# A change to a kernel

A Trainium2 kernel in raw Bass. Each change is traced through the code before it is run; then its result is given, and at the end why.

## The inputs

The reference program's inputs, by name, type and shape:

~~~text
x: float32 [30000, 128]
src: int32 [30000]
dst: int32 [30000]
node_vec1: float32 [30000, 1]
L0_gnn_W_fc: float32 [128, 128]
L0_gnn_gamma: float32 [128]
L0_gnn_beta: float32 [128]
L1_gnn_W1: float32 [256, 128]
L1_gnn_b1: float32 [128]
L1_gnn_W2: float32 [128, 1]
L1_gnn_b2: float32 [1]
L1_gnn_gamma: float32 [128]
L1_gnn_beta: float32 [128]
~~~

## The kernel

This version passes the check below. Lines that stand in the diff are not repeated here, as marked.

~~~python
from contextlib import ExitStack
import concourse.bass as bass
from concourse import mybir
F32 = mybir.dt.float32
BF16 = mybir.dt.bfloat16
I32 = mybir.dt.int32
ALU = mybir.AluOpType
ACT = mybir.ActivationFunctionType
P = 128
EPS = 1e-5
N_CONSTS = 12
BN_STEPS = 7
BANK_PAIR = [0, 2, 4, 6, 2]
ACT_NORM_FROM = 3
BIG = 1.6e38
PEELED = 2
ROWS = 125
TPC = 4
CHUNK = ROWS * TPC
ESLOTS = 3
NPART = 120
TPN = 5
# ... lines 23 to 34 stand in the diff
    N, D = x.shape
    E = src.shape[0]
    assert N == E and D == P and E % (CHUNK * ESLOTS) == 0
    EC = E // CHUNK
    ET = E // ROWS
    PER_PART = N // NPART
    NCH = PER_PART // TPN
    EROWS = E // NPART
    HALVES = EROWS // ROWS
    assert HALVES == 2 and NCH % NSLOTS == 0 and PER_PART * NPART == N
    keep_dram = nc.dram_tensor("keep_scratch", (E,), BF16, kind="Internal").ap()
    gate_dram = nc.dram_tensor("gate_scratch", (E,), BF16, kind="Internal").ap()
    hout_dram = nc.dram_tensor("hout_scratch", (N, D), F32, kind="Internal").ap()
    x1_dram = nc.dram_tensor("x1_scratch", (N, D), F32, kind="Internal").ap()
    agg_dram = nc.dram_tensor("agg_scratch", (N, D), F32, kind="Internal").ap()
    def node_chunk(table, c):
        return table.rearrange("(p j) f -> p j f", p=NPART)[:, bass.ds(c * TPN, TPN), :]
    with ExitStack() as ctx:
        def sb(name, shape, dt=F32):
            return ctx.enter_context(nc.sbuf_tensor(name, shape, dt))
        def sem(name):
# ... lines 56 to 63 stand in the diff
            at, views = 0, []
            for n in sizes:
                views.append(arena[:, at:at + n])
                at += n
            assert at <= ARENA, at
            return views
        SRC, DST, END = range(3)
        idx_all = sb("idx_all", [P, EC + ESLOTS, 3, TPC], I32)
        idx_now = sb("idx_now", [P, ESLOTS, 3, TPC], I32)
        ident = sb("ident", [P, P])
        w_fc_sb = sb("w_fc_sb", [P, P])
        w_fcT = sb("w_fcT", [P, P])
        w1_sb = sb("w1_sb", [P, 2, P])
        w2_col = sb("w2_col", [P, 1])
# ... lines 78 to 96 stand in the diff
        rows_y = [v.rearrange("p (t f) -> p t f", f=D) for v in V[6:9]]
        xsT, xdT, zsT, e_t, delta = V[9:14]
        gmax = V[14:17]
        c_t, ex_t = V[17:19]
        den, num, y_t = V[19:22], V[22:25], V[25]
        hid, att_w = V[12], V[13]
        msg = V[17]
        aggT = V[19:22]
# ... lines 105 to 120 stand in the diff
        shifted = sem("shifted")
        ident_zero = sem("ident_zero")
        ident_ready = sem("ident_ready")
        small = sem("small")
        tables = sem("tables")
        idx_turned = sem("idx_turned")
# ... lines 127 to 133 stand in the diff
                gathered=sems(f"gathered{n}_", ESLOTS), gates=sems(f"gates{n}_", ESLOTS),
                scattered=sems(f"scattered{n}_", ESLOTS), staged=sem(f"staged{n}"),
                turned=sem(f"turned{n}"), copied=sem(f"copied{n}"), product=sem(f"product{n}"),
                zs_copied=sem(f"zs_copied{n}"), weight=sem(f"weight{n}"), y_turned=sem(f"y_turned{n}"),
                y_rows=sem(f"y_rows{n}"), y_ready=sem(f"y_ready{n}"), logit=sem(f"logit{n}"))
        L0, L1 = edge_sems(0), edge_sems(1)
        e_ready, carry_ready, gmax_ready, delta_ready = (sem(s) for s in ("e_ready", "carry_ready", "gmax_ready", "delta_ready"))
        act_step, exps_ready, w_ready, den_ready, num_ready = (sem(s) for s in ("act_step", "exps_ready", "w_ready", "den_ready", "num_ready"))
        rec_ready, ln_small = sem("rec_ready"), sem("ln_small")
        msg_ready = sem("msg_ready")
# ... lines 144 to 157 stand in the diff
            loads = [(src_i, src.rearrange("(p j) -> p j", p=NPART)),
                     (dst_i, dst.rearrange("(p j) -> p j", p=NPART)),
                     (w_fc_sb[:, :], w_fc), (w1_sb[:, :, :], w1.rearrange("(a k) h -> k a h", a=2)),
                     (w2_col[:, :], w2), (b1_col, col(b1)), (b2_col, b2.partition_broadcast(P)),
                     (g0_col, col(gamma0)), (be0_col, col(beta0)),
                     (g1_row[:, :], gamma1.partition_broadcast(NPART)),
                     (be1_row[:, :], beta1.partition_broadcast(NPART)),
                     (snorm_sb[:, :], snorm.rearrange("(p j) o -> p (j o)", p=NPART))]
            assert len(loads) == N_CONSTS
            for to, fr in loads:
                sp.dma_start(to, fr).then_inc(consts, 16)
            sp.wait_ge(minus_one, 1)
            last = (NPART - 1) * EROWS
            sp.dma_start(nxt_i[0:NPART - 1, :], dst[1:last + 1].rearrange("(p j) -> p j", j=EROWS)).then_inc(shifted, 16)
            sp.dma_start(nxt_i[NPART - 1:NPART, 0:EROWS - 1], dst[last + 1:E].rearrange("(p j) -> p j", p=1)).then_inc(shifted, 16)
            sp.dma_start(prv_i[0:1, 1:EROWS], dst[0:EROWS - 1].rearrange("(p j) -> p j", p=1)).then_inc(shifted, 16)
            sp.dma_start(prv_i[1:NPART, :], dst[EROWS - 1:E - 1].rearrange("(p j) -> p j", j=EROWS)).then_inc(shifted, 16)
# ... lines 175 to 219 stand in the diff
        def _(pool):
            pool.memset(nxt_i, -1)
            pool.memset(prv_i, -1).then_inc(minus_one, 1)
            pool.memset(zeros, 0.0).then_inc(zeros_ready, 1)
            pool.memset(ident[:, :], 0.0).then_inc(ident_zero, 1)
            pool.wait_ge(ident_zero, 1)
            pool.affine_select(out=ident[:, :], in_=ident[:, :], compare_op=ALU.not_equal, fill=1.0, base=0,
                               pattern=[[-1, P]], channel_multiplier=1).then_inc(ident_ready, 1)
            def gather(L, table, k, u, i):
                if later(k, ESLOTS):
                    pool.wait_ge(L["turned"], k - ESLOTS + 1)
                    pool.nop(nofuse=True)
                if later(k, 2 * ESLOTS):
                    pool.wait_ge(L["scattered"][u], (i - 1) * 16 * TPC)
                pool.tensor_copy(idx_now[0:ROWS, u, :, :],
                                 idx_all[0:ROWS, bass.ds(k, 1), :, :].rearrange("r o n t -> r (o n) t")).then_inc(L["staged"], 1)
                pool.wait_ge(L["staged"], k + 1)
                pool.nop(nofuse=True)
                for t in range(TPC):
                    for n, rows in ((SRC, rows_s), (DST, rows_d)):
                        pool.indirect_dma_start(
                            out=rows[u][0:ROWS, t, :], out_offset=None, in_=table,
                            in_offset=bass.IndirectOffsetOnAxis(ap=idx_now[0:ROWS, u, n, t:t + 1], axis=0),
                        ).then_inc(L["gathered"][u], 16)
            def scatter(L, table, k, u):
                pool.wait_ge(L["y_rows"], k + 1)
                pool.nop(nofuse=True)
                for t in range(TPC):
                    pool.indirect_dma_start(
# ... lines 249 to 257 stand in the diff
                    for u in range(ESLOTS):
                        gather(L, table, i * ESLOTS + u, u, i)
                        scatter(L, result, i * ESLOTS + u - ESLOTS, u)
                for u in range(ESLOTS):
                    pool.wait_ge(L["scattered"][u], (EC // ESLOTS - 1) * 16 * TPC)
                    pool.tensor_copy(idx_now[0:ROWS, u, END, :], idx_all[0:ROWS, EC + u, END, :]).then_inc(L["staged"], 1)
                    pool.wait_ge(L["staged"], EC + u + 1)
# ... lines 265 to 274 stand in the diff
            pe.wait_ge(consts, 16 * N_CONSTS)
            pe.wait_ge(tables, 3)
            for n, tab in enumerate((src_f, dst_f, end_f)):
                for h in range(HALVES):
                    mm = pe.transpose(banks[n][0:ROWS, h * NPART:(h + 1) * NPART],
                                      tab[:, h * ROWS:(h + 1) * ROWS], ident[0:NPART, 0:NPART])
                mm.then_inc(idx_turned, 1)
            pe.transpose(banks[3][:, 0:P], w_fc_sb[:, :], ident[:, :]).then_inc(idx_turned, 1)
            def turn(L, k, u, i):
                pe.wait_ge(L["gathered"][u], (i + 1) * 32 * TPC)
                if later(k, 1):
                    pe.wait_ge(L["copied"], k)
                for bank, rows in ((0, rows_s), (1, rows_d)):
                    for t in range(TPC):
                        mm = pe.transpose(banks[bank][:, t * ROWS:(t + 1) * ROWS], rows[u][0:ROWS, t, :], ident[0:ROWS, 0:ROWS])
                mm.then_inc(L["turned"], 1)
            def turn_back(L, k, ys):
                pe.wait_ge(L["y_ready"], k + 1)
                if later(k, 1):
                    pe.wait_ge(L["y_rows"], k)
                for t in range(TPC):
                    mm = pe.transpose(banks[4][0:ROWS, t * D:(t + 1) * D], ys[:, t * ROWS:(t + 1) * ROWS], ident[:, :])
                mm.then_inc(L["y_turned"], 1)
            def step0(k, u, i):
                turn(L0, k, u, i)
                pe.wait_ge(L0["copied"], k + 1)
                if later(k, 1):
                    pe.wait_ge(L0["zs_copied"], k)
                    pe.wait_ge(e_ready, k)
                pe.matmul(banks[2][:, 0:CHUNK], w_fcT[:, :], xsT, start=True, stop=True)
                pe.matmul(banks[3][:, 0:CHUNK], w_fcT[:, :], xdT, start=True, stop=True).then_inc(L0["product"], 1)
# ... lines 306 to 328 stand in the diff
                if later(k, 1):
                    pe.wait_ge(L1["zs_copied"], k)
                pe.matmul(banks[2][:, 0:CHUNK], w1_sb[:, 0, :], xsT, start=True, stop=False)
                pe.matmul(banks[2][:, 0:CHUNK], w1_sb[:, 1, :], xdT, start=False, stop=True).then_inc(L1["product"], 1)
                if later(k, 1):
                    turn_back(L1, k - 1, aggT[(u - 1) % ESLOTS])
                pe.wait_ge(L1["zs_copied"], k + 1)
# ... lines 336 to 346 stand in the diff
                    act.wait_ge(free, k + 1 - lag)
                act.copy(xsT, banks[0][:, 0:CHUNK])
                act.copy(xdT, banks[1][:, 0:CHUNK]).then_inc(L["copied"], 1)
            def copy_rows(L, k, u, i):
                act.wait_ge(L["y_turned"], k + 1)
                if later(k, ESLOTS):
                    act.wait_ge(L["scattered"][u], i * 16 * TPC)
                act.copy(rows_y[u][0:ROWS], banks[4][0:ROWS, :].rearrange("p (t f) -> p t f", f=D)).then_inc(L["y_rows"], 1)
            def step0(k, u, i):
                copy_in(L0, k, L0["product"], 1)
                act.wait_ge(L0["product"], k + 1)
                if later(k, 1):
                    act.wait_ge(w_ready, k)
                act.copy(zsT, banks[2][:, 0:CHUNK]).then_inc(L0["zs_copied"], 1)
                if later(k, 1):
                    copy_rows(L0, k - 1, (u - 1) % ESLOTS, i if u else i - 1)
                act.wait_ge(delta_ready, k + 1)
                if later(k, 1):
                    act.wait_ge(num_ready, k)
                act.activation(c_t, delta, ACT.Relu).then_inc(act_step, 1)
                act.activation(ex_t, delta, ACT.Relu, scale=-1.0).then_inc(act_step, 1)
# ... lines 368 to 395 stand in the diff
                copy_in(L1, k, msg_ready, 1)
                act.wait_ge(L1["product"], k + 1)
                if later(k, 1):
                    act.wait_ge(L1["logit"], k)
                act.activation(hid, banks[2][:, 0:CHUNK], ACT.Relu, bias=b1_col).then_inc(L1["zs_copied"], 1)
                if later(k, 1):
                    copy_rows(L1, k - 1, (u - 1) % ESLOTS, i if u else i - 1)
                act.wait_ge(L1["logit"], k + 1)
                if later(k, 1):
# ... lines 405 to 420 stand in the diff
            dve.memset(eps_col, EPS)
            dve.memset(eps_n[:, :], EPS)
            dve.wait_ge(consts, 16 * N_CONSTS)
            dve.wait_ge(shifted, 64)
            dve.tensor_copy(src_f, src_i).then_inc(tables, 1)
            dve.tensor_copy(dst_f, dst_i).then_inc(tables, 1)
            dve.tensor_tensor(same_f, dst_i, nxt_i, ALU.is_equal).then_inc(small, 1)
            dve.wait_ge(small, 1)
            dve.wait_ge(tables, 2)
            dve.scalar_tensor_tensor(out=end_f, in0=same_f, scalar=float(N), in1=dst_f, op0=ALU.mult, op1=ALU.add).then_inc(tables, 1)
            dve.tensor_tensor(keep_b, dst_i, prv_i, ALU.is_equal).then_inc(tables, 1)
            dve.tensor_scalar(gate_b, same_f, 2 * BIG, -BIG, ALU.mult, ALU.add).then_inc(tables, 1)
            dve.tensor_copy(w2_wide[:, :], w2_col[:, 0:1].to_broadcast([P, P])).then_inc(tables, 1)
            for n, first in ((SRC, 0), (DST, 0), (END, ESLOTS)):
                dve.wait_ge(idx_turned, n + 1)
                for h in range(HALVES):
                    last = dve.tensor_copy(idx_all[0:ROWS, first:first + EC, n, h::HALVES],
                                           banks[n][0:ROWS, h * NPART:(h + 1) * NPART].rearrange("r (k t) -> r k t", k=EC))
                last.then_inc(idx_ready, 1)
            dve.wait_ge(idx_turned, 4)
            dve.tensor_copy(w_fcT[:, :], banks[3][:, 0:P]).then_inc(idx_ready, 1)
            dve.wait_ge(gates_stored, 32)
            dve.wait_ge(idx_ready, 4)
            dve.memset(gmax[0][:, 0:1], -BIG).then_inc(carry_ready, 1)
            def step0(k, u, i):
                dve.wait_ge(L0["zs_copied"], k + 1)
                dve.tensor_tensor(e_t, banks[3][:, 0:CHUNK], zsT, ALU.mult).then_inc(e_ready, 1)
                prev = gmax[(u - 1) % ESLOTS]
                first = not later(k, 1)
                if not first:
                    dve.wait_ge(gmax_ready, k)
                    dve.tensor_copy(gmax[u][:, 0:1], prev[:, CHUNK:CHUNK + 1]).then_inc(carry_ready, 1)
                dve.wait_ge(e_ready, k + 1)
                dve.wait_ge(L0["gates"][u], loads_done(i))
                dve.tensor_tensor_scan(gmax[u][:, 1:CHUNK + 1], e_t, gate_t[u][:, 0:CHUNK],
                                       -BIG if first else prev[:, CHUNK:CHUNK + 1], ALU.max, ALU.min).then_inc(gmax_ready, 1)
                dve.wait_ge(carry_ready, k + 1)
                dve.wait_ge(gmax_ready, k + 1)
                dve.tensor_tensor(delta, e_t, gmax[u][:, 0:CHUNK], ALU.subtract).then_inc(delta_ready, 1)
                dve.wait_ge(exps_ready, k + 1)
                d, dp = den[u], den[(u - 1) % ESLOTS]
                q, qp = num[u], num[(u - 1) % ESLOTS]
                dve.tensor_tensor(e_t, ex_t, zsT, ALU.mult).then_inc(w_ready, 1)
                dve.tensor_tensor_scan(d, c_t, ex_t, 0.0 if first else dp[:, CHUNK - 1:CHUNK], ALU.mult, ALU.add).then_inc(den_ready, 1)
                dve.wait_ge(w_ready, k + 1)
                dve.tensor_tensor_scan(q, c_t, e_t, 0.0 if first else qp[:, CHUNK - 1:CHUNK], ALU.mult, ALU.add).then_inc(num_ready, 1)
                dve.wait_ge(den_ready, k + 1)
                dve.wait_ge(num_ready, k + 1)
                if later(k, 1):
                    dve.wait_ge(L0["y_turned"], k)
# ... lines 471 to 492 stand in the diff
            dve.reciprocal(rs_col, sd_col).then_inc(bn_step, 1)
            dve.wait_ge(bn_step, 2)
            dve.tensor_tensor(a_col, g0_col, rs_col, ALU.mult).then_inc(bn_step, 1)
            dve.wait_ge(bn_step, 3)
            dve.tensor_tensor(ma_col, mv0[:, 0:1], a_col, ALU.mult).then_inc(bn_step, 1)
# ... lines 498 to 532 stand in the diff
            dve.tensor_tensor(m_d, me, mo, ALU.subtract).then_inc(ln_small, 1)
            dve.tensor_tensor(v_s, qe, qo, ALU.add).then_inc(ln_small, 1)
            dve.wait_ge(ln_small, 3)
            dve.tensor_tensor(m_d, m_d, m_d, ALU.mult).then_inc(ln_step, 1)
            dve.tensor_scalar(v_s, v_s, 1.0 / D, None, ALU.mult).then_inc(ln_step, 1)
            dve.wait_ge(ln_step, 2)
            dve.scalar_tensor_tensor(out=v_q, in0=m_d, scalar=0.25, in1=v_s, op0=ALU.mult, op1=ALU.add).then_inc(ln_step, 1)
            dve.wait_ge(ln_sqrt, 1)
            dve.reciprocal(rstd1, v_s).then_inc(ln_step, 1)
            dve.wait_ge(ln_step, 4)
            dve.scalar_tensor_tensor(out=mb1, in0=m_s, scalar=-0.5, in1=rstd1, op0=ALU.mult, op1=ALU.mult).then_inc(ln_step, 1)
# ... lines 544 to 550 stand in the diff
                dve.wait_ge(L1["weight"], k + 1)
                if later(k, 1):
                    dve.wait_ge(L1["y_ready"], k)
                dve.tensor_tensor(msg, att_w, xsT, ALU.mult).then_inc(msg_ready, 1)
                dve.wait_ge(msg_ready, k + 1)
                dve.wait_ge(L1["gates"][u], loads_done(i))
                if later(k, ESLOTS):
# ... lines 558 to 604 stand in the diff
    import numpy as _np
    import concourse.bacc as _bacc
    from concourse import mybir as _mybir
    from concourse.bass_utils import run_bass_kernel_spmd as _run
    nc = _bacc.Bacc("TRN2", target_bir_lowering=False, num_devices=1)
    arrays, args = {}, []
    for name in _INS:
        a = _np.ascontiguousarray(inputs[name])
        arrays[f"in_{name}"] = a
        args.append(nc.dram_tensor(f"in_{name}", a.shape, _mybir.dt.from_np(a.dtype), kind="ExternalInput").ap())
    out = nc.dram_tensor("out_0", inputs["x"].shape, _mybir.dt.float32, kind="ExternalOutput").ap()
    gnn_two_layers(nc, *args, out)
    r = _run(nc, [arrays], core_ids=[0])
    return r.results[0]["out_0"]
~~~

## The check

Each version is built for the chip and then run in the instruction-level simulator with its race detector on. The run must end, and the outputs must be finite and agree with the reference within bounds. A version can fail by a data race, a semaphore race, a deadlock, NaN or inf, wrong values, a read of memory that it has not written, or a refusal by the build. The simulator fills memory that was never written with NaN and refuses most reads of bytes that still belong to an earlier tile.

## Change 1, to the kernel above

~~~diff
--- before.py
+++ after.py
@@ -23,12 +23,18 @@
 NSLOTS = 5
 def later(k, n):
     return not isinstance(k, int) or k >= n
-def loop_steps(eng, count, slots, step):
+def pipeline(eng, count, slots, *stages):
+    def step(k, u, i):
+        for lag, fn in stages:
+            if later(k, lag) and (not isinstance(k, int) or k - lag < count):
+                fn(k - lag, (u - lag) % slots, i + (u - lag) // slots)
     for k in range(PEELED * slots):
         step(k, k % slots, k // slots)
     with eng.Fori(PEELED, count // slots) as i:
         for u in range(slots):
             step(i * slots + u, u, i)
+    for k in range(count, count + max(lag for lag, _ in stages)):
+        step(k, k % slots, k // slots)
 def loads_done(i):
     return 16 * (i + 1)
 def gnn_two_layers(nc, x, src, dst, snorm, w_fc, gamma0, beta0, w1, b1, w2, b2, gamma1, beta1, out):
@@ -56,8 +62,16 @@
             return ctx.enter_context(nc.semaphore(name))
         def sems(name, n):
             return [sem(f"{name}{i}") for i in range(n)]
-        banks = [ctx.enter_context(nc.psum_tensor(f"bank{i}", [P, 512], F32)) for i in range(8)]
-        nodes = sb("nodes", [NPART, PER_PART, D])
+        psum = ctx.enter_context(nc.psum_tensor("psum", [P, 8 * 512], F32))
+        banks = [psum[:, 512 * i:512 * (i + 1)] for i in range(8)]
+        CW = TPN * D
+        node_table = sb("node_table", [P, NCH * CW])
+        def node_cols(c):
+            return node_table[:, bass.ds(c * CW, TPN * NPART)]
+        def node_rows(c):
+            return node_table[0:NPART, bass.ds(c * CW, CW)].rearrange("p (j f) -> p j f", f=D)
+        def node_row(c, j):
+            return node_table[0:NPART, bass.ds(c * CW + j * D, D)]
         ARENA = 16400
         arena = sb("arena", [P, ARENA])
         def carve(sizes):
@@ -78,19 +92,17 @@
         w2_wide = sb("w2_wide", [P, P])
         cols = sb("cols", [P, 16])
         b1_col, b2_col, g0_col, be0_col = (cols[:, i:i + 1] for i in range(4))
-        eps_col, sd_col, rs_col, a_col, ma_col, b_col = (cols[:, i:i + 1] for i in range(4, 10))
-        mv0 = cols[:, 10:12]
+        eps_col, sd_col, rs_col, a_col, ma_col, b_col, na_col, nb_col = (cols[:, i:i + 1] for i in range(4, 12))
+        mv0 = cols[:, 12:14]
         g1_row = sb("g1_row", [NPART, D])
         be1_row = sb("be1_row", [NPART, D])
-        a_row = sb("a_row", [NPART, D])
-        b_row = sb("b_row", [NPART, D])
         snorm_sb = sb("snorm_sb", [NPART, PER_PART])
         A = carve([EROWS] * 9)
         src_i, dst_i, nxt_i, prv_i = (a[0:NPART].bitcast(I32) for a in A[0:4])
         src_f, dst_f, same_f, end_f = (a[0:NPART] for a in A[4:8])
         bf = A[8][0:NPART].bitcast(BF16)
         keep_b, gate_b = bf[:, 0:EROWS], bf[:, EROWS:2 * EROWS]
-        ZER = 640
+        ZER = max(TPN, TPC) * D
         V = carve([TPC * D] * 9 + [CHUNK] * 5 + [CHUNK + 1] * 3 + [CHUNK] * 9 + [CHUNK // 2] * 3 + [ZER])
         rows_s = [v.rearrange("p (t f) -> p t f", f=D) for v in V[0:3]]
         rows_d = [v.rearrange("p (t f) -> p t f", f=D) for v in V[3:6]]
@@ -105,16 +117,16 @@
         gate_t = [v.bitcast(BF16) for v in V[26:29]]
         zeros = V[29]
         NV = carve([TPN * D] * (4 * NSLOTS) + [PER_PART * 6] + [PER_PART] * 6)
+        relu_c, exp_c = ([v[:, 0:TPN * NPART] for v in NV[NSLOTS * i:NSLOTS * (i + 1)]] for i in (1, 2))
         nview = [v[0:NPART].rearrange("p (j f) -> p j f", f=D) for v in NV[0:4 * NSLOTS]]
         nx, nv, ne, no = (nview[NSLOTS * i:NSLOTS * (i + 1)] for i in range(4))
         st1 = NV[20][0:NPART].rearrange("p (j s) -> p j s", s=6)
         m_s, m_d, v_s, v_q, rstd1, mb1 = (v[0:NPART] for v in NV[21:27])
-        a_wide = sb("a_wide", [P, NPART])[:, :]
-        b_wide = sb("b_wide", [P, NPART])[:, :]
         st0 = sb("st0", [P, 2 * NCH, 6])
+        st3 = sb("st3", [NPART, NSLOTS, TPN, 6])
         st2 = sb("st2", [NPART, NSLOTS, TPN, 6])
-        mv2 = sb("mv2", [NPART, NSLOTS, TPN, 2])
-        rs2 = sb("rs2", [NPART, NSLOTS, TPN])
+        mvA, mvB = (sb(n, [NPART, NSLOTS, TPN, 2]) for n in ("mvA", "mvB"))
+        rsA, mbA, rsB, mbB = (sb(n, [NPART, NSLOTS, TPN]) for n in ("rsA", "mbA", "rsB", "mbB"))
         eps_n = sb("eps_n", [NPART, 1])
         consts = sem("consts")
         minus_one = sem("minus_one")
@@ -127,7 +139,8 @@
         idx_ready = sem("idx_ready")
         gates_stored = sem("gates_stored")
         zeros_ready = sem("zeros_ready")
-        zeroed = sem("zeroed")
+        hout_zeroed = sem("hout_zeroed")
+        agg_zeroed = sem("agg_zeroed")
         block = ctx.enter_context(nc.Block())
         def edge_sems(n):
             return dict(
@@ -144,14 +157,15 @@
         hout_loaded = sems("hout_loaded", NSLOTS)
         kept = sem("kept")
         scaled, node_turned, stats0 = sem("scaled"), sem("node_turned"), sem("stats0")
-        bn_step, bn_sqrt, ab_turned, ab_ready = sem("bn_step"), sem("bn_sqrt"), sem("ab_turned"), sem("ab_ready")
+        bn_step, bn_sqrt = sem("bn_step"), sem("bn_sqrt")
         x_loaded = sems("x_loaded", NSLOTS)
-        va_ready, v_ready, neg_ready, elu_ready, t_ready, s_ready = (sem(s) for s in ("va_ready", "v_ready", "neg_ready", "elu_ready", "t_ready", "s_ready"))
+        neg_ready, pos_ready, exp_ready, elu_ready, elu_turned, s_ready = (
+            sem(s) for s in ("neg_ready", "pos_ready", "exp_ready", "elu_ready", "elu_turned", "s_ready"))
         stats1, ln_step, ln_sqrt, norm_dve, norm_act = (sem(s) for s in ("stats1", "ln_step", "ln_sqrt", "norm_dve", "norm_act"))
         x1_stored = sem("x1_stored")
         agg_loaded = sems("agg_loaded", NSLOTS)
         out_stored = sems("out_stored", NSLOTS)
-        n2 = {s: sem("n2_" + s) for s in ("att", "st", "mv", "sd", "rs", "xb", "t", "s", "stb", "mvb", "sdb", "rsb", "out")}
+        n2 = {s: sem("n2_" + s) for s in ("att", "xb", "t", "s", "stA", "mvA", "sdA", "rsA", "mbA", "normA", "stB", "mvB", "sdB", "rsB", "mbB", "normB")}
         @block.sync
         def _(sp):
             col = lambda v: v.rearrange("(p o) -> p o", o=1)
@@ -175,45 +189,46 @@
             sp.wait_ge(tables, 6)
             sp.dma_start(keep_dram.rearrange("(p j) -> p j", p=NPART), keep_b).then_inc(gates_stored, 16)
             sp.dma_start(gate_dram.rearrange("(p j) -> p j", p=NPART), gate_b).then_inc(gates_stored, 16)
+            sp.wait_ge(gates_stored, 32)
             sp.wait_ge(zeros_ready, 1)
-            def zero_rows(c):
-                sp.dma_start(node_chunk(hout_dram, c), zeros[0:NPART].rearrange("p (j f) -> p j f", f=D)).then_inc(zeroed, 16)
-                sp.dma_start(node_chunk(agg_dram, c), zeros[0:NPART].rearrange("p (j f) -> p j f", f=D)).then_inc(zeroed, 16)
-            with sp.Fori(0, NCH) as c:
-                zero_rows(c)
-            sp.wait_ge(gates_stored, 32)
-            def gate_load(L, table, used):
+            def gate_load(L, table, used, zero=None):
                 def step(k, u, i):
                     if later(k, ESLOTS):
                         sp.wait_ge(used, k - ESLOTS + 1)
                     sp.dma_start(gate_t[u][:, 0:CHUNK], table[bass.ds(k * CHUNK, CHUNK)].partition_broadcast(P)).then_inc(L["gates"][u], 16)
+                    if zero is not None:
+                        sp.dma_start(zero[bass.ds(k * CHUNK, CHUNK), :].rearrange("(p t) f -> p t f", t=TPN),
+                                     zeros[0:CHUNK // TPN, 0:CW].rearrange("p (t f) -> p t f", f=D)).then_inc(agg_zeroed, 16)
                 return step
-            loop_steps(sp, EC, ESLOTS, gate_load(L0, gate_dram, gmax_ready))
+            pipeline(sp, EC, ESLOTS, (0, gate_load(L0, gate_dram, gmax_ready, agg_dram)))
             for u in range(ESLOTS):
                 sp.wait_ge(L0["scattered"][u], 16 * TPC * (EC // ESLOTS))
             def hout_load(c, u, i):
                 if later(c, NSLOTS):
                     sp.wait_ge(scaled, c - NSLOTS + 1)
                 sp.dma_start(nx[u], node_chunk(hout_dram, c)).then_inc(hout_loaded[u], 16)
-            loop_steps(sp, NCH, NSLOTS, hout_load)
+            pipeline(sp, NCH, NSLOTS, (0, hout_load))
             def x_load(c, u, i):
                 if later(c, NSLOTS):
                     sp.wait_ge(s_ready, c - NSLOTS + 1)
                 sp.dma_start(nx[u], node_chunk(x, c)).then_inc(x_loaded[u], 16)
             sp.wait_ge(scaled, NCH)
-            loop_steps(sp, NCH, NSLOTS, x_load)
+            pipeline(sp, NCH, NSLOTS, (0, x_load))
             with sp.Fori(0, NCH) as c:
                 sp.wait_ge(norm_dve, c + 1)
                 sp.wait_ge(norm_act, c + 1)
-                sp.dma_start(node_chunk(x1_dram, c), nodes[:, bass.ds(c * TPN, TPN), :]).then_inc(x1_stored, 16)
-            loop_steps(sp, EC, ESLOTS, gate_load(L1, keep_dram, L1["y_ready"]))
+                sp.dma_start(node_chunk(x1_dram, c), node_rows(c)).then_inc(x1_stored, 16)
+            pipeline(sp, EC, ESLOTS, (0, gate_load(L1, keep_dram, L1["y_ready"])))
             for u in range(ESLOTS):
                 sp.wait_ge(L1["scattered"][u], 16 * TPC * (EC // ESLOTS))
             def agg_load(c, u, i):
                 if later(c, NSLOTS):
-                    sp.wait_ge(n2["t"], c - NSLOTS + 1)
+                    sp.wait_ge(n2["normA"], c - NSLOTS + 1)
                 sp.dma_start(nx[u], node_chunk(agg_dram, c)).then_inc(agg_loaded[u], 16)
-            loop_steps(sp, NCH, NSLOTS, agg_load)
+            def out_store(c, u, i):
+                sp.wait_ge(n2["normB"], c + 1)
+                sp.dma_start(node_chunk(out, c), no[u]).then_inc(out_stored[u], 16)
+            pipeline(sp, NCH, NSLOTS, (0, agg_load), (4, out_store))
             for u in range(NSLOTS):
                 sp.wait_ge(out_stored[u], 16 * (NCH // NSLOTS))
         @block.gpsimd
@@ -249,9 +264,11 @@
                         out=table, out_offset=bass.IndirectOffsetOnAxis(ap=idx_now[0:ROWS, u, END, t:t + 1], axis=0),
                         in_=rows_y[u][0:ROWS, t, :], in_offset=None, bounds_check=N - 1, oob_is_err=False,
                     ).then_inc(L["scattered"][u], 16)
-            def edge_pass(L, table, result):
+            def edge_pass(L, table, result, zeroed, chunks):
                 for k in range(PEELED * ESLOTS):
                     gather(L, table, k, k % ESLOTS, k // ESLOTS)
+                    if k == ESLOTS:
+                        pool.wait_ge(zeroed, 16 * chunks)
                     if k >= ESLOTS:
                         scatter(L, result, k - ESLOTS, k % ESLOTS)
                 with pool.Fori(PEELED, EC // ESLOTS) as i:
@@ -265,10 +282,18 @@
                     scatter(L, result, EC - ESLOTS + u, u)
             pool.wait_ge(idx_ready, 3)
             pool.wait_ge(gates_stored, 32)
-            pool.wait_ge(zeroed, 32 * NCH)
-            edge_pass(L0, x, hout_dram)
+            edge_pass(L0, x, hout_dram, hout_zeroed, NCH)
             pool.wait_ge(x1_stored, 16 * NCH)
-            edge_pass(L1, x1_dram, agg_dram)
+            edge_pass(L1, x1_dram, agg_dram, agg_zeroed, EC)
+            def add_rows(c, u, i):
+                pool.wait_ge(agg_loaded[u], loads_done(i))
+                pool.nop(nofuse=True)
+                pool.tensor_tensor(nx[u], nx[u], node_rows(c), ALU.add).then_inc(n2["att"], 1)
+                if later(c, NSLOTS):
+                    pool.wait_ge(n2["mvB"], c - NSLOTS + 1)
+                    pool.nop(nofuse=True)
+                pool.tensor_tensor(ne[u], node_rows(c), be1_row[:, :].unsqueeze(1).to_broadcast([NPART, TPN, D]), ALU.add).then_inc(n2["xb"], 1)
+            pipeline(pool, NCH, NSLOTS, (0, add_rows))
         @block.tensor
         def _(pe):
             pe.wait_ge(ident_ready, 1)
@@ -306,23 +331,29 @@
                 if later(k, 1):
                     turn_back(L0, k - 1, y_t)
             pe.wait_ge(idx_ready, 4)
-            loop_steps(pe, EC, ESLOTS, step0)
+            pipeline(pe, EC, ESLOTS, (0, step0))
             turn_back(L0, EC - 1, y_t)
             def turn_nodes(c, u, i):
                 pe.wait_ge(scaled, c + 1)
                 if later(c, 2):
-                    pe.wait_ge(stats0, c - 1)
+                    pe.wait_ge(kept, c - 1)
                 pair = BANK_PAIR[u]
                 for j in range(TPN):
                     mm = pe.transpose(banks[pair + j // 3][:, (j % 3) * NPART:(j % 3 + 1) * NPART],
                                       nv[u][:, j, :], ident[0:NPART, 0:NPART])
                 mm.then_inc(node_turned, 1)
             pe.wait_ge(L0["y_rows"], EC)
-            loop_steps(pe, NCH, NSLOTS, turn_nodes)
-            pe.wait_ge(bn_step, BN_STEPS)
-            for bank, c in ((4, a_wide), (5, b_wide)):
-                mm = pe.matmul(banks[bank][0:NPART, 0:D], c, ident[:, :], start=True, stop=True)
-            mm.then_inc(ab_turned, 1)
+            pipeline(pe, NCH, NSLOTS, (0, turn_nodes))
+            def turn_elu(c, u, i):
+                pe.wait_ge(elu_ready, c + 1)
+                if later(c, 2):
+                    pe.wait_ge(s_ready, c - 1)
+                pair = BANK_PAIR[u]
+                for j in range(TPN):
+                    mm = pe.transpose(psum[0:NPART, pair * 512 + j * D:pair * 512 + (j + 1) * D],
+                                      relu_c[u][:, j * NPART:(j + 1) * NPART], ident[:, :])
+                mm.then_inc(elu_turned, 1)
+            pipeline(pe, NCH, NSLOTS, (0, turn_elu))
             def step1(k, u, i):
                 turn(L1, k, u, i)
                 pe.wait_ge(L1["copied"], k + 1)
@@ -336,11 +367,14 @@
                 if later(k, 1):
                     pe.wait_ge(L1["weight"], k)
                 pe.matmul(banks[3][:, 0:CHUNK], w2_wide[:, :], hid, start=True, stop=True).then_inc(L1["logit"], 1)
-            pe.wait_ge(ab_ready, 2)
-            loop_steps(pe, EC, ESLOTS, step1)
+            pe.wait_ge(s_ready, NCH)
+            pipeline(pe, EC, ESLOTS, (0, step1))
             turn_back(L1, EC - 1, aggT[(EC - 1) % ESLOTS])
         @block.scalar
         def _(act):
+            act.wait_ge(zeros_ready, 1)
+            with act.Fori(0, NCH) as c:
+                act.dma_start(node_chunk(hout_dram, c), zeros[0:NPART, 0:CW].rearrange("p (j f) -> p j f", f=D)).then_inc(hout_zeroed, 16)
             def copy_in(L, k, free, lag):
                 act.wait_ge(L["turned"], k + 1)
                 if later(k, lag):
@@ -368,28 +402,31 @@
                 act.wait_ge(act_step, 2 * k + 2)
                 act.activation(c_t, c_t, ACT.Exp, scale=-1.0)
                 act.activation(ex_t, ex_t, ACT.Exp, scale=-1.0).then_inc(exps_ready, 1)
-            loop_steps(act, EC, ESLOTS, step0)
+            pipeline(act, EC, ESLOTS, (0, step0))
             copy_rows(L0, EC - 1, (EC - 1) % ESLOTS, EC // ESLOTS - 1)
-            def keep_rows(c, u, i):
-                act.wait_ge(scaled, c + 1)
-                act.copy(nodes[:, bass.ds(c * TPN, TPN), :], nv[u]).then_inc(kept, 1)
-            loop_steps(act, NCH, NSLOTS, keep_rows)
+            def keep_cols(c, u, i):
+                act.wait_ge(node_turned, c + 1)
+                pair = BANK_PAIR[u]
+                act.copy(node_table[:, bass.ds(c * CW, 3 * NPART)], banks[pair][:, 0:3 * NPART])
+                act.copy(node_table[:, bass.ds(c * CW + 3 * NPART, 2 * NPART)], banks[pair + 1][:, 0:2 * NPART]).then_inc(kept, 1)
+            pipeline(act, NCH, NSLOTS, (0, keep_cols))
             act.wait_ge(bn_step, 1)
             act.activation(sd_col, mv0[:, 1:2], ACT.Sqrt, bias=eps_col).then_inc(bn_sqrt, 1)
+            act.wait_ge(bn_step, BN_STEPS)
             def elu(c, u, i):
-                act.wait_ge(v_ready, c + 1)
-                if later(c, NSLOTS):
-                    act.wait_ge(t_ready, c - NSLOTS + 1)
-                act.activation(ne[u], nv[u], ACT.Relu, scale=-1.0).then_inc(neg_ready, 1)
+                if later(c, NSLOTS):
+                    act.wait_ge(elu_turned, c - NSLOTS + 1)
+                act.activation(exp_c[u], node_cols(c), ACT.Relu, scale=na_col, bias=nb_col).then_inc(neg_ready, 1)
+                act.activation(relu_c[u], node_cols(c), ACT.Relu, scale=a_col, bias=b_col).then_inc(pos_ready, 1)
                 act.wait_ge(neg_ready, c + 1)
-                act.activation(ne[u], ne[u], ACT.Exp, scale=-1.0).then_inc(elu_ready, 1)
-            loop_steps(act, NCH, NSLOTS, elu)
+                act.activation(exp_c[u], exp_c[u], ACT.Exp, scale=-1.0).then_inc(exp_ready, 1)
+            pipeline(act, NCH, NSLOTS, (0, elu))
             act.wait_ge(ln_step, 3)
             act.activation(v_s, v_q, ACT.Sqrt, bias=eps_n[:, :]).then_inc(ln_sqrt, 1)
             act.wait_ge(ln_step, 5)
             with act.Fori(0, NCH) as c:
                 for j in range(ACT_NORM_FROM, TPN):
-                    row = nodes[:, bass.ds(c * TPN + j, 1), :].rearrange("p o f -> p (o f)")
+                    row = node_row(c, j)
                     a = act.activation(row, row, ACT.Identity, bias=mb1[:, bass.ds(c * TPN + j, 1)], scale=rstd1[:, bass.ds(c * TPN + j, 1)])
                 a.then_inc(norm_act, 1)
             def step1(k, u, i):
@@ -405,16 +442,29 @@
                     act.wait_ge(msg_ready, k)
                 act.activation(att_w, banks[3][:, 0:CHUNK], ACT.Sigmoid, bias=b2_col).then_inc(L1["weight"], 1)
             act.wait_ge(x1_stored, 16 * NCH)
-            loop_steps(act, EC, ESLOTS, step1)
+            pipeline(act, EC, ESLOTS, (0, step1))
             copy_rows(L1, EC - 1, (EC - 1) % ESLOTS, EC // ESLOTS - 1)
-            def roots(c, u, i):
-                act.wait_ge(n2["mv"], c + 1)
-                act.activation(rs2[:, u, :], mv2[:, u, :, 1:2].rearrange("p j o -> p (j o)"), ACT.Sqrt, bias=eps_n[:, :]).then_inc(n2["sd"], 1)
-                act.wait_ge(n2["mvb"], c + 1)
-                act.activation(rs2[:, u, :], mv2[:, u, :, 1:2].rearrange("p j o -> p (j o)"), ACT.Sqrt, bias=eps_n[:, :]).then_inc(n2["sdb"], 1)
-                act.wait_ge(n2["out"], c + 1)
-                act.dma_start(node_chunk(out, c), no[u]).then_inc(out_stored[u], 16)
-            loop_steps(act, NCH, NSLOTS, roots)
+            def root(mv, rs, ready, done):
+                def stage(c, u, i):
+                    act.wait_ge(ready, c + 1)
+                    act.activation(rs[:, u, :], mv[:, u, :, 1:2].rearrange("p j o -> p (j o)"), ACT.Sqrt, bias=eps_n[:, :]).then_inc(done, 1)
+                return stage
+            def norm_a(c, u, i):
+                act.wait_ge(n2["mbA"], c + 1)
+                if later(c, NSLOTS):
+                    act.wait_ge(n2["normB"], c - NSLOTS + 1)
+                for j in range(TPN):
+                    last = act.activation(nv[u][:, j, :], nx[u][:, j, :], ACT.Identity, bias=mbA[:, u, j:j + 1], scale=rsA[:, u, j:j + 1])
+                last.then_inc(n2["normA"], 1)
+            def norm_b(c, u, i):
+                act.wait_ge(n2["mbB"], c + 1)
+                if later(c, NSLOTS):
+                    act.wait_ge(out_stored[u], 16 * i)
+                for j in range(TPN):
+                    last = act.activation(no[u][:, j, :], nv[u][:, j, :], ACT.Identity, bias=mbB[:, u, j:j + 1], scale=rsB[:, u, j:j + 1])
+                last.then_inc(n2["normB"], 1)
+            pipeline(act, NCH, NSLOTS, (0, root(mvA, rsA, n2["mvA"], n2["sdA"])), (1, norm_a),
+                     (2, root(mvB, rsB, n2["mvB"], n2["sdB"])), (3, norm_b))
         @block.vector
         def _(dve):
             dve.memset(idx_all[:, 0:ESLOTS, END, :], 0)
@@ -471,22 +521,20 @@
                 dve.reciprocal(y_t, d).then_inc(rec_ready, 1)
                 dve.wait_ge(rec_ready, k + 1)
                 dve.tensor_tensor(y_t, q, y_t, ALU.mult).then_inc(L0["y_ready"], 1)
-            loop_steps(dve, EC, ESLOTS, step0)
-            def stats(c, u):
-                dve.wait_ge(node_turned, c + 1)
-                pair = BANK_PAIR[u]
-                dve.bn_stats(st0[:, bass.ds(2 * c, 1), :].rearrange("p o s -> p (o s)"), banks[pair][:, 0:3 * NPART])
-                dve.bn_stats(st0[:, bass.ds(2 * c + 1, 1), :].rearrange("p o s -> p (o s)"), banks[pair + 1][:, 0:2 * NPART]).then_inc(stats0, 1)
+            pipeline(dve, EC, ESLOTS, (0, step0))
+            HALF = TPN * NPART // 2
+            def stats(c, u, i):
+                dve.wait_ge(kept, c + 1)
+                for h in range(2):
+                    last = dve.bn_stats(st0[:, bass.ds(2 * c + h, 1), :].rearrange("p o s -> p (o s)"),
+                                        node_table[:, bass.ds(c * CW + h * HALF, HALF)])
+                last.then_inc(stats0, 1)
             def scale_rows(c, u, i):
                 dve.wait_ge(hout_loaded[u], loads_done(i))
                 if later(c, NSLOTS):
                     dve.wait_ge(node_turned, c - NSLOTS + 1)
-                    dve.wait_ge(kept, c - NSLOTS + 1)
                 dve.tensor_tensor(nv[u], nx[u], snorm_sb[:, bass.ds(c * TPN, TPN)].unsqueeze(2).to_broadcast([NPART, TPN, D]), ALU.mult).then_inc(scaled, 1)
-                if later(c, 1):
-                    stats(c - 1, (u - 1) % NSLOTS)
-            loop_steps(dve, NCH, NSLOTS, scale_rows)
-            stats(NCH - 1, NSLOTS - 1)
+            pipeline(dve, NCH, NSLOTS, (0, scale_rows), (2, stats))
             dve.wait_ge(stats0, NCH)
             dve.bn_aggr(mv0, st0[:, :, :].rearrange("p c s -> p (c s)")).then_inc(bn_step, 1)
             dve.wait_ge(bn_sqrt, 1)
@@ -498,35 +546,23 @@
             dve.wait_ge(bn_step, 4)
             dve.tensor_tensor(b_col, be0_col, ma_col, ALU.subtract).then_inc(bn_step, 1)
             dve.wait_ge(bn_step, 5)
-            dve.tensor_copy(a_wide, a_col.to_broadcast([P, NPART])).then_inc(bn_step, 1)
+            dve.tensor_scalar(na_col, a_col, -1.0, None, ALU.mult).then_inc(bn_step, 1)
+            dve.tensor_scalar(nb_col, b_col, -1.0, None, ALU.mult).then_inc(bn_step, 1)
             dve.wait_ge(kept, NCH)
-            dve.wait_ge(node_turned, NCH)
-            dve.tensor_copy(b_wide, b_col.to_broadcast([P, NPART])).then_inc(bn_step, 1)
-            dve.wait_ge(ab_turned, 1)
-            dve.tensor_copy(a_row[:, :], banks[4][0:NPART, 0:D]).then_inc(ab_ready, 1)
-            dve.tensor_copy(b_row[:, :], banks[5][0:NPART, 0:D]).then_inc(ab_ready, 1)
-            dve.wait_ge(ab_ready, 2)
+            def add_exp(c, u, i):
+                dve.wait_ge(exp_ready, c + 1)
+                dve.tensor_tensor(relu_c[u], relu_c[u], exp_c[u], ALU.add).then_inc(elu_ready, 1)
             def finish_rows(c, u, i):
-                rows = nodes[:, bass.ds(c * TPN, TPN), :]
-                dve.wait_ge(elu_ready, c + 1)
+                dve.wait_ge(elu_turned, c + 1)
                 dve.wait_ge(x_loaded[u], loads_done(i))
-                dve.scalar_tensor_tensor(out=nx[u], in0=ne[u], scalar=-1.0, in1=nx[u], op0=ALU.add, op1=ALU.add).then_inc(t_ready, 1)
-                dve.wait_ge(t_ready, c + 1)
-                dve.scalar_tensor_tensor(out=rows, in0=nv[u], scalar=0.0, in1=nx[u], op0=ALU.max, op1=ALU.add).then_inc(s_ready, 1)
+                pair = BANK_PAIR[u]
+                dve.scalar_tensor_tensor(out=node_rows(c), in0=psum[0:NPART, pair * 512:pair * 512 + CW].rearrange("p (j f) -> p j f", f=D),
+                                         scalar=-1.0, in1=nx[u], op0=ALU.add, op1=ALU.add).then_inc(s_ready, 1)
                 dve.wait_ge(s_ready, c + 1)
                 for j in range(TPN):
-                    last = dve.bn_stats(st1[:, bass.ds(c * TPN + j, 1), :].rearrange("p o s -> p (o s)"),
-                                        nodes[:, bass.ds(c * TPN + j, 1), :].rearrange("p o f -> p (o f)"))
+                    last = dve.bn_stats(st1[:, bass.ds(c * TPN + j, 1), :].rearrange("p o s -> p (o s)"), node_row(c, j))
                 last.then_inc(stats1, 1)
-            def affine_rows(c, u, i):
-                rows = nodes[:, bass.ds(c * TPN, TPN), :]
-                dve.tensor_tensor(nv[u], rows, a_row[:, :].unsqueeze(1).to_broadcast([NPART, TPN, D]), ALU.mult).then_inc(va_ready, 1)
-                dve.wait_ge(va_ready, c + 1)
-                dve.tensor_tensor(nv[u], nv[u], b_row[:, :].unsqueeze(1).to_broadcast([NPART, TPN, D]), ALU.add).then_inc(v_ready, 1)
-                if later(c, 1):
-                    finish_rows(c - 1, (u - 1) % NSLOTS, i if u else i - 1)
-            loop_steps(dve, NCH, NSLOTS, affine_rows)
-            finish_rows(NCH - 1, NSLOTS - 1, NCH // NSLOTS - 1)
+            pipeline(dve, NCH, NSLOTS, (0, add_exp), (1, finish_rows))
             dve.wait_ge(stats1, NCH)
             me, qe, mo, qo = (st1[:, :, i] for i in (1, 2, 4, 5))
             dve.tensor_tensor(m_s, me, mo, ALU.add).then_inc(ln_small, 1)
@@ -544,7 +580,7 @@
             dve.wait_ge(ln_step, 5)
             with dve.Fori(0, NCH) as c:
                 for j in range(ACT_NORM_FROM):
-                    row = nodes[:, bass.ds(c * TPN + j, 1), :].rearrange("p o f -> p (o f)")
+                    row = node_row(c, j)
                     a = dve.tensor_scalar(row, row, rstd1[:, bass.ds(c * TPN + j, 1)], mb1[:, bass.ds(c * TPN + j, 1)], ALU.mult, ALU.add)
                 a.then_inc(norm_dve, 1)
             def step1(k, u, i):
@@ -558,47 +594,37 @@
                     dve.wait_ge(L1["y_turned"], k - ESLOTS + 1)
                 dve.tensor_tensor_scan(aggT[u], gate_t[u][:, 0:CHUNK], msg,
                                        0.0 if not later(k, 1) else aggT[(u - 1) % ESLOTS][:, CHUNK - 1:CHUNK], ALU.mult, ALU.add).then_inc(L1["y_ready"], 1)
-            loop_steps(dve, EC, ESLOTS, step1)
-            def row_stats(c, u, src_rows, st_sem, mv_sem):
+            pipeline(dve, EC, ESLOTS, (0, step1))
+            def row_stats(rows, st, mv, c, u, st_sem, mv_sem):
                 for j in range(TPN):
-                    last = dve.bn_stats(st2[:, u, j, :], src_rows[:, j, :])
+                    last = dve.bn_stats(st[:, u, j, :], rows[:, j, :])
                 last.then_inc(st_sem, 1)
                 dve.wait_ge(st_sem, c + 1)
                 dve.nop(nofuse=True)
                 for j in range(TPN):
-                    last = dve.bn_aggr(mv2[:, u, j, :], st2[:, u, j, :])
+                    last = dve.bn_aggr(mv[:, u, j, :], st[:, u, j, :])
                 last.then_inc(mv_sem, 1)
-            def norm_rows(c, u, i):
-                rows = nodes[:, bass.ds(c * TPN, TPN), :]
-                dve.wait_ge(agg_loaded[u], loads_done(i))
-                dve.tensor_tensor(nx[u], nx[u], rows, ALU.add).then_inc(n2["att"], 1)
-                dve.tensor_tensor(ne[u], rows, be1_row[:, :].unsqueeze(1).to_broadcast([NPART, TPN, D]), ALU.add).then_inc(n2["xb"], 1)
+            def stats_a(c, u, i):
                 dve.wait_ge(n2["att"], c + 1)
-                row_stats(c, u, nx[u], n2["st"], n2["mv"])
-                dve.wait_ge(n2["mv"], c + 1)
-                for j in range(TPN):
-                    last = dve.scalar_tensor_tensor(out=nv[u][:, j, :], in0=nx[u][:, j, :], scalar=mv2[:, u, j, 0:1], in1=g1_row[:, :], op0=ALU.subtract, op1=ALU.mult)
-                last.then_inc(n2["t"], 1)
-                dve.wait_ge(n2["sd"], c + 1)
-                dve.reciprocal(rs2[:, u, :], rs2[:, u, :]).then_inc(n2["rs"], 1)
-                dve.wait_ge(n2["rs"], c + 1)
+                row_stats(nx[u], st2, mvA, c, u, n2["stA"], n2["mvA"])
+            def scale_shift(mv, rs, mb, sd_sem, rs_sem, mb_sem):
+                def stage(c, u, i):
+                    dve.wait_ge(sd_sem, c + 1)
+                    dve.reciprocal(rs[:, u, :], rs[:, u, :]).then_inc(rs_sem, 1)
+                    dve.wait_ge(rs_sem, c + 1)
+                    dve.scalar_tensor_tensor(out=mb[:, u, :], in0=mv[:, u, :, 0:1].rearrange("p j o -> p (j o)"), scalar=-1.0,
+                                             in1=rs[:, u, :], op0=ALU.mult, op1=ALU.mult).then_inc(mb_sem, 1)
+                return stage
+            def stats_b(c, u, i):
+                dve.wait_ge(n2["normA"], c + 1)
+                dve.tensor_tensor(nv[u], nv[u], g1_row[:, :].unsqueeze(1).to_broadcast([NPART, TPN, D]), ALU.mult).then_inc(n2["t"], 1)
+                dve.wait_ge(n2["xb"], c + 1)
                 dve.wait_ge(n2["t"], c + 1)
-                dve.wait_ge(n2["xb"], c + 1)
-                for j in range(TPN):
-                    last = dve.scalar_tensor_tensor(out=nv[u][:, j, :], in0=nv[u][:, j, :], scalar=rs2[:, u, j:j + 1], in1=ne[u][:, j, :], op0=ALU.mult, op1=ALU.add)
-                last.then_inc(n2["s"], 1)
+                dve.tensor_tensor(nv[u], nv[u], ne[u], ALU.add).then_inc(n2["s"], 1)
                 dve.wait_ge(n2["s"], c + 1)
-                row_stats(c, u, nv[u], n2["stb"], n2["mvb"])
-                dve.wait_ge(n2["mvb"], c + 1)
-                dve.wait_ge(n2["sdb"], c + 1)
-                dve.reciprocal(rs2[:, u, :], rs2[:, u, :]).then_inc(n2["rsb"], 1)
-                dve.wait_ge(n2["rsb"], c + 1)
-                if later(c, NSLOTS):
-                    dve.wait_ge(out_stored[u], 16 * i)
-                for j in range(TPN):
-                    last = dve.tensor_scalar(no[u][:, j, :], nv[u][:, j, :], mv2[:, u, j, 0:1], rs2[:, u, j:j + 1], ALU.subtract, ALU.mult)
-                last.then_inc(n2["out"], 1)
-            loop_steps(dve, NCH, NSLOTS, norm_rows)
+                row_stats(nv[u], st3, mvB, c, u, n2["stB"], n2["mvB"])
+            pipeline(dve, NCH, NSLOTS, (0, stats_a), (1, scale_shift(mvA, rsA, mbA, n2["sdA"], n2["rsA"], n2["mbA"])),
+                     (2, stats_b), (3, scale_shift(mvB, rsB, mbB, n2["sdB"], n2["rsB"], n2["mbB"])))
 _INS = ["x", "src", "dst", "node_vec1", "L0_gnn_W_fc", "L0_gnn_gamma", "L0_gnn_beta", "L1_gnn_W1", "L1_gnn_b1",
         "L1_gnn_W2", "L1_gnn_b2", "L1_gnn_gamma", "L1_gnn_beta"]
 def kernel(**inputs):
~~~

### Trace

1. The hunks, in order.
- `loop_steps` becomes `pipeline` with lagged stages.
- One PSUM tensor `psum` [128, 4096] is viewed as eight `banks`. `nodes` becomes `node_table` with row and column views.
- `cols` gains `na_col` and `nb_col`. `a_row`, `b_row`, `a_wide`, `b_wide` go. `relu_c` and `exp_c` view the bytes of `nv` and `ne`. `st3`, `mvA/B`, `rsA/B`, `mbA/B` arrive.
- `zeroed` splits into `hout_zeroed` (ACT queue) and `agg_zeroed` (SP queue, inside the L0 `gate_load`).
- SP takes over the output stores through `out_store`.
- Pool's zero wait moves to `k == ESLOTS`, and Pool gains `add_rows`.
- PE gains `turn_elu`. ACT gains `keep_cols`, a column ELU and both final norms. DVE gains `add_exp`, a new `finish_rows`, and staged statistics.

2. Sizes. E = N = 30000 gives EROWS = 250, so HALVES = 2. Then PER_PART = 250, NCH = 50, EC = 60 and CW = 640. `node_table` is 32000 floats per partition, as `nodes` was. V ends at 4608 + 2500 + 1503 + 4500 + 750 + 640 = 14501 and NV at 12800 + 1500 + 1500 = 15800, both under 16400. Small additions are offset by the four removed buffers. Space closes.

3. `pipeline` indices. With slots 5, the prologue runs k = 0..9, the loop 10..49, and the tail 50 up to 49 + the largest lag. At k = 50, lag 1: slot (0 - 1) % 5 = 4, i = 10 - 1 = 9, chunk 49. A middle trip k = 25, lag 3 gives slot 2, i = 4, chunk 22 = 4*5 + 2. At k = 0 `later` rejects lag 1. Every chunk runs once.

4. `hout` zeroing. ACT waits `zeros_ready`, then issues 50 DMAs, so `hout_zeroed` reaches 800. Pool waits 16*50 = 800 at k = 3, before its first scatter. Gathers of x ahead of it touch no hout bytes. Both the zero writes and their reads of `zeros` are thereby ordered before later work.

5. Batch norm and PSUM. `turn_nodes` writes `BANK_PAIR` 0, 2, 4, 6, 2. Pair 2 recurs at distances 3 and 2 (u = 4, then u = 1). `pe.wait_ge(kept, c - 1)` proves chunk c-2 was copied, so the closest reuse is safe. ACT copies 360 + 240 columns; DVE takes two 300-column `bn_stats` after `kept` c+1. `bn_step` counts aggr, reciprocal, a, ma, b, na, nb = 7, equal to `BN_STEPS`. ACT therefore has all four coefficients before the ELU.

6. ELU. relu(ax+b) + exp(-relu(-ax-b)) - 1 is the right value. Nothing waits on `pos_ready`; is `relu_c` complete when DVE adds? Exp follows it on ACT and DVE waits `exp_ready`; the Trainium skill's PSUM page describes the ScalarE queue as strict FIFO, and the kernel's two-copy `copied` increment relies on that order. `turn_elu` puts j = 0..3 in one bank and j = 4 at the start of the next, so no transpose crosses a bank. DVE then reads 640 columns over two banks; the skill's errata page permits one instruction to read multiple banks. `s_ready >= c - 1` protects reuse at distance 2. Columns 600..639 that `keep_cols` leaves unwritten are not read by `node_cols`; `node_rows` writes them first.

7. Final pipeline. At trip c: SP loads c and stores c-4; Pool adds c; DVE runs stats c, shift c-1, stats_b c-2, shift_b c-3; ACT runs root c, norm_a c-1, root_b c-2, norm_b c-3. SP's store of c-4 needs norm_b(c-4), done in ACT trip c-1, which needs only load c-1. No cycle. `mbB[u]` reuse: `norm_a(c)` waits `normB >= c - 4`, and DVE's `stats_b(c)` waits `normA`, so norm_b(c-5) precedes the rewrite. Pool rewrites `ne[u]` after `mvB >= c - 4`, which follows its read. `no[u]` waits `out_stored[u] >= 16 * i`. Pool operands are all SBUF. This closes.

8. `agg` zeroing. `gate_load` issues, per k, a DMA from `zeros[0:100, 0:640]` to 500 rows of `agg_dram` with `.then_inc(agg_zeroed, 16)`, for a total of 960. The only wait is Pool's `pool.wait_ge(zeroed, 16 * chunks)` in the L1 call, at k = 3. Destination bytes are safe: that wait precedes the first L1 scatter. The source is a separate question: what reuses `zeros` before that wait?

9. `zeros` is `V[29]`, floats 13861..14500 of the arena. In NV, `st1` is floats 12800..14299 and `m_s` 14300..14549. So `finish_rows` writes onto `zeros`: statistics row r sits at 12800 + 6r. Row 176 covers 13856..13861, the first touch, at chunk 35, j = 1. Row 249 reaches 14299. Partitions 0..99 are shared. `m_s` follows on 14300 and up.

10. Is the last zero read (k = 59) ordered before those writes? SP issues it after `gmax_ready >= 57`, then waits only L0 `scattered`, then issues hout loads. DVE reaches `finish_rows` through `hout_loaded`, `kept`, `elu_turned` and `x_loaded`. None carries `agg_zeroed`. The last L0 gate load is issued before zero DMA 59, so `gates` proves nothing about it. The later hout and x loads share the SP queue, but the Trainium skill's DMA page states that completion is not FIFO per issuing engine, and that a completion semaphore is the ordering available. The zero DMA spans 100 partitions and runs on 10 engines by that page's rule; a 120-partition load uses 15. Issue order alone is left.

11. Did the old form have this exposure? Pool waited `zeroed` for all 32*50 before the L0 pass, and its scatters led to SP's and DVE's later work. The removed wait carried this ordering; its L1 replacement comes after `x1_stored`, hence after all `st1` writes.

12. Weighing. Slots, banks, counts and arithmetic close. What remains is a DMA read of `zeros` against DVE writes of `st1` and `m_s` in the same arena bytes, with no semaphore between. In time the DMA will very likely have finished, so values should agree; a detector that goes by semaphores should report it, while one that takes a queue as FIFO would not. The forecast is a data race on the arena, with that detector question as the main doubt.

Verdict before the run: it fails with a data race (chance of passing: 34 in 100).

### Result

The version passed the check.

## Why change 1 passed

A near version failed with a data race:

~~~text
RaceCondition: Single-core race (core 0)
READ(arena) without proper synchronization with prior op WRITE(arena) which is Pool instruction #7, but this READ is only synchronized with Pool instructions through #6. The current op is SDMA packets on HWDGE queue of SP (qSPDynamicHW) engines 0,1,2,3,4 (#19 on engine 0).
Prior Instruction I-516 :  PL Memset out=[dt.float32@arena_set+13861:[[16400, 128], [1, 640]]] mode=Const constant=0  update:S[zeros_ready]++1
[cut]
~~~

From that version to this one (the hunks that bear on the fault; 4 others are left out):

~~~diff
--- before.py
+++ after.py
@@ -191,4 +191,5 @@
             sp.dma_start(gate_dram.rearrange("(p j) -> p j", p=NPART), gate_b).then_inc(gates_stored, 16)
             sp.wait_ge(gates_stored, 32)
+            sp.wait_ge(zeros_ready, 1)
             def gate_load(L, table, used, zero=None):
                 def step(k, u, i):
@@ -197,6 +198,6 @@
                     sp.dma_start(gate_t[u][:, 0:CHUNK], table[bass.ds(k * CHUNK, CHUNK)].partition_broadcast(P)).then_inc(L["gates"][u], 16)
                     if zero is not None:
-                        sp.dma_start(zero[bass.ds(k * CHUNK, CHUNK), :].rearrange("(p t) f -> p t f", t=TPC),
-                                     zeros[0:ROWS, 0:TPC * D].rearrange("p (t f) -> p t f", f=D)).then_inc(agg_zeroed, 16)
+                        sp.dma_start(zero[bass.ds(k * CHUNK, CHUNK), :].rearrange("(p t) f -> p t f", t=TPN),
+                                     zeros[0:CHUNK // TPN, 0:CW].rearrange("p (t f) -> p t f", f=D)).then_inc(agg_zeroed, 16)
                 return step
             pipeline(sp, EC, ESLOTS, (0, gate_load(L0, gate_dram, gmax_ready, agg_dram)))
~~~

The new DMA in `gate_load` reads `zeros` on SP, while Pool writes it with `pool.memset(zeros, 0.0).then_inc(zeros_ready, 1)`. The line that keeps this right is `sp.wait_ge(zeros_ready, 1)` ahead of the pipeline. The near version lacks it. Its message pairs the memset I-516, at arena offset 13861, with an SP read synchronized only through Pool #6 when the memset is #7. The five engines named fit that version's 125 partitions.

The other end is the later reuse of those bytes by `st1` and `m_s`. No wait names `agg_zeroed` before them, yet an order exists. By the Trainium skill's DMA page, HWDGE uses the lowest-numbered k engines, and a semaphore increment lands only after every earlier write from its SDMA engine. The zero DMA spans 100 partitions, so engines 0 to 9. Each later `hout_load` spans 120, so engines 0 to 14. DVE's `dve.wait_ge(hout_loaded[u], loads_done(i))` therefore covers the earlier zero writes, hence their reads, before `finish_rows`. That the simulator credits this same per-engine rule is likely; its message counts packets per engine, but no run isolates it.

On a chip. No chip run of this version is shown, and a pass in the simulator leaves that open.

The trace in hindsight. Step 10 went wrong. It worked out 10 engines against 15, then closed on "Issue order alone is left." It assumed that completion "not FIFO per issuing engine" leaves nothing, without checking that the later load uses every engine of the earlier DMA. The page's counterexample is a later DMA on fewer engines. `zeros[0:CHUNK // TPN, 0:CW]` has 100 partitions and `nx[u]` has 120, and the full count on `hout_loaded` needs all 15 engines, each with a strongly ordered increment. Those shapes show the order before any run.

Step 11 is true as written: the removed `zeroed` wait did give this order, but its loss leaves no gap, because `hout_loaded` gives the order too. Step 12 repeats the error of step 10: its "with no semaphore between" is false, since `hout_loaded` lies between, and so a detector that goes by semaphores need not report a race. Step 8 never checked SP's own first read against the memset; `sp.wait_ge(zeros_ready, 1)`, which the near version lacks, closes it. The arena offsets of step 9 are right, and the message confirms 13861.

To carry over. When a change adds an HWDGE read of a shared buffer, check the wait on the buffer's writer before the first read. For later reuse, compare engine sets: a waited later DMA on the same HWDGE queue covers the whole of an earlier one only if it uses all of that one's engines.
